# A change to a kernel

A Trainium2 kernel in raw Bass. Each change is traced through the code before it is run; then its result is given, and at the end why.

## The inputs

From the reference program:

~~~python
kernel_name = 'mk_seq_postln_d1_jaxref_r4_0c6e3d'
_drawn_inputs = setup_inputs
def setup_inputs(seed: int=0):
    np.random.seed(seed)
    _w = jnp.asarray
    def _L0_attn_setup():
        import jax, jax.numpy as jnp
        import numpy as np
        import math
        DIM = 256
        HEADS = 16
        HEAD_DIM = DIM // HEADS
        B, N = (1, 1024)
        key = jax.random.key(seed)
        k1, k2, k3, k4 = jax.random.split(key, 4)
        content = jax.random.normal(k1, (B, N, DIM), dtype=jnp.float32)
        Wq = jnp.eye(DIM, dtype=jnp.float32) + 0.02 * jax.random.normal(k2, (DIM, DIM), dtype=jnp.float32)
        Wk = jnp.eye(DIM, dtype=jnp.float32) + 0.02 * jax.random.normal(k3, (DIM, DIM), dtype=jnp.float32)
        Wv = jnp.eye(DIM, dtype=jnp.float32) + 0.02 * jax.random.normal(k4, (DIM, DIM), dtype=jnp.float32)
        return {'content': content, 'Wq': Wq, 'Wk': Wk, 'Wv': Wv}
    _L0_attn_in = _L0_attn_setup()
    def _L0_ffn_setup():
        import jax, jax.numpy as jnp
        import numpy as np
        import math
        DMODEL = 256
        DFF = 1024
        NUM_EXPERTS = 8
        TOPK = 2
        CAP_FACTOR = 1.25
        EPS = 1.1920929e-07
        def _trunc_normal(key, shape, fan_in, scale=1.0):
            std = scale * (1.0 / fan_in) ** 0.5
            return jax.random.truncated_normal(key, -2.0, 2.0, shape, jnp.float32) * std
        key = jax.random.key(seed)
        ks = jax.random.split(key, 5)
        return {'x': jax.random.normal(ks[0], (2, 512, DMODEL), jnp.float32), 'router_weight': _trunc_normal(ks[1], (NUM_EXPERTS, DMODEL), DMODEL), 'ff_pre_act_weight': _trunc_normal(ks[2], (NUM_EXPERTS, DFF, DMODEL), DMODEL), 'gate_weight': _trunc_normal(ks[3], (NUM_EXPERTS, DFF, DMODEL), DMODEL), 'ff_post_act_weight': _trunc_normal(ks[4], (NUM_EXPERTS, DMODEL, DFF), DFF)}
    _L0_ffn_in = _L0_ffn_setup()
    _d = {'L0_attn_content': _L0_attn_in['content'], 'L0_attn_Wq': _L0_attn_in['Wq'], 'L0_attn_Wk': _L0_attn_in['Wk'], 'L0_attn_Wv': _L0_attn_in['Wv'], 'L0_ffn_router_weight': _L0_ffn_in['router_weight'], 'L0_ffn_ff_pre_act_weight': _L0_ffn_in['ff_pre_act_weight'], 'L0_ffn_gate_weight': _L0_ffn_in['gate_weight'], 'L0_ffn_ff_post_act_weight': _L0_ffn_in['ff_post_act_weight']}
    _x0 = _d['L0_attn_content']
    _d['L0_attn_content'] = jax.random.normal(jax.random.fold_in(jax.random.key(seed), 1), (2, 2048, 256), dtype=_x0.dtype)
    del _x0
    return _d
def setup_inputs(seed=0):
    import zlib
    import numpy as np
    out = dict(_drawn_inputs(seed))
    spreads = {}
    factors = {}
    for name, (base, spread) in spreads.items():
        noise = np.random.default_rng([zlib.crc32(name.encode()), seed]).standard_normal(out[name].shape)
        drawn = base * np.exp(spread * noise) if base else spread * noise
        out[name] = jnp.asarray(drawn.astype(out[name].dtype))
    for name, factor in factors.items():
        out[name] = (out[name] * factor).astype(out[name].dtype)
    return out
~~~

## The kernel

This version passes the check below. Parts that the changes do not touch are left out, as marked.

~~~python
import concourse.bass as bass
from concourse import mybir
from contextlib import ExitStack
FP32 = mybir.dt.float32
BF16 = mybir.dt.bfloat16
FP32R = mybir.dt.float32r
I32 = mybir.dt.int32
U32 = mybir.dt.uint32
ALU = mybir.AluOpType
ACT = mybir.ActivationFunctionType
AX = mybir.AxisListType
P = 128
B, N, D = 2, 2048, 256
H, HD = 16, 16
T = B * N
NH = B * H
DC = D // P
TT = T // P
NT = N // P
BLK = 512
E, TOPK, F = 8, 2, 1024
FC = F // P
CAP = 1280
CT = CAP // P
GA = 512
GC = CAP - 2 * GA
NA, NC = GA // P, GC // P
NSLOT = E * CT
# ... lines 29 to 34 left out
NG = N // BLK
# ... lines 36 to 62 left out
GH = 4
NGP = NH // GH
GPB = H // GH
# ... lines 66 to 77 left out
SLOTS = score_slots()
NS = len(SLOTS)
# ... lines 80 to 101 left out
TURN_AT = (14, 35, 57, 93)
# ... lines 103 to 113 left out
    opened, last = set(), {}
# ... lines 115 to 137 left out
LW = 32
# ... lines 139 to 171 left out
        last = nc.vector.tensor_tensor(rstd, rstd, tmp, ALU.mult)
# ... lines 173 to 175 left out
def program(nc, x_tok, x_T, wq, wk, wv, wr_T, w1_T, wg_T, w2_T, out):
    ctx = ExitStack()
    with ctx:
        def sem(name):
            return ctx.enter_context(nc.semaphore(name))
        def sb(stack, name, shape, dt=FP32):
            return stack.enter_context(nc.sbuf_tensor(name, shape, dt))
        def ps(stack, name, shape, dt=FP32):
            return stack.enter_context(nc.psum_tensor(name, shape, dt))
# ... lines 185 to 189 left out
        ident = sb(ctx, "ident", [P, P])
        ones = sb(ctx, "ones", [P, P])
        before = sb(ctx, "before", [P, P])
        after = sb(ctx, "after", [P, 4, P])
        one_head = sb(ctx, "one_head", [P, DC, H], BF16)
        flag = sb(ctx, "flag", [1, 4], I32)
# ... lines 196 to 269 left out
        with ExitStack() as st, nc.Block() as block:
# ... lines 271 to 318 left out
            def _(sp):
# ... lines 320 to 337 left out
                for n in range(NB):
# ... lines 339 to 353 left out
                    b, cols = n // NG, slice(n % NG * BLK, (n % NG + 1) * BLK)
                    for i in range(2):
                        sp.wait_ge(proj_split, U + U * n + DC * (i + 1))
                        for s in range(3):
                            sp.dma_start(split_dram[i, s, b * D:(b + 1) * D, cols].rearrange("(c p) t -> p c t", p=P),
                                         parts[:, s, DC * i:DC * (i + 1), cols]).then_inc(parts_stored[n % NG], 16)
                    sp.wait_ge(v_read, 4 + 4 * (n + 1))
                    at = n % NG * 4 * VW
                    sp.dma_start(v_dram[b * GPB:(b + 1) * GPB, :, at:at + 4 * VW].rearrange("g p c -> p g c"),
                                 vst[:, n % NG].rearrange("p g t c -> p g (t c)")).then_inc(parts_stored[n % NG], 16)
# ... lines 364 to 367 left out
            def _(pe):
# ... lines 369 to 405 left out
                nc.tensor.matmul(proj[0:1, 0, 0:H], top[:], ident[0:H, 0:H], start=True, stop=True).then_inc(top_row, 1)
            @block.scalar
            def _(act):
                act.sem_inc(v_read, 4)
                def split_w(m):
                    act.wait_ge(w_loaded[m], 16)
                    nc.scalar.activation(w[0][:, m], w_in[:, m], ACT.Copy).then_inc(w_hi, 1)
                def split_x(n):
                    act.wait_ge(xT_loaded[n % XR], n // XR * 16 + 16)
                    for c in range(DC):
                        nc.scalar.activation(x[0][:, n % 2, c, :], xT[:, n % XR, c, :], ACT.Copy).then_inc(x_hi, 1)
                def one_block(b, i, j):
# ... lines 418 to 422 left out
                    cols = bass.ds(i * (2 * BLK) + j * BLK, BLK)
                    for u in range(U + 1):
                        at = i * (2 * U) + (b * (U * NB // B) + j * U + u)
                        if u < U:
                            act.wait_ge(proj_ready, at + 1)
                            nc.scalar.activation(sq[:, u, :], proj[:, u, :], ACT.Square).then_inc(sq_ready, 1)
                            nc.scalar.activation(parts[:, 0, u, cols], proj[:, u, :], ACT.Copy).then_inc(hi_ready, 1)
                        if u >= 1:
                            act.wait_ge(proj_read, at + U)
                            nc.scalar.activation(parts[:, 1, u - 1, cols], rest[:, (u - 1) % 2, :], ACT.Copy).then_inc(mid_ready, 1)
                    if (b, i, j) == (0, 0, 0):
                        act.wait_ge(none_ready, 4)
                    for t in range(4):
                        act.wait_ge(v_ready, i * 8 + (b * (4 * NB // B) + 4 * j + 2 * (t // 2) + 2))
                        nc.scalar.activation(vst[:, bass.ds(i * 2 + j, 1), :, t, :].rearrange("p o g (h c) -> p (o g) h c", c=HD + 1)[:, :, :, 0:HD],
                                             vps[:, t // 2, t % 2, :].rearrange("p (g h d) -> p g h d", g=GPB, h=GH),
                                             ACT.Copy).then_inc(v_read, 1)
# ... lines 440 to 447 left out
                nc.scalar.activation(shift[:, 1, 0:N - BLK], qn[:, 0:N - BLK], ACT.Identity, bias=k8[:], scale=0.125).then_inc(shift_ready, 1)
            @block.vector
            def _(dve):
# ... lines 451 to 460 left out
                def one_block(b, i, j):
# ... lines 462 to 474 left out
                    nc.vector.tensor_reduce(qm[:, bass.ds(i * 2 + j, 1)], norm[0:H, 0, :], AX.X, ALU.max).then_inc(norm_read, 1)
                    nc.vector.tensor_reduce(kn[:, bass.ds(i * 2 + j, 1)], norm[0:H, 1, :], AX.X, ALU.max).then_inc(norm_read, 1)
                    if not (b == B - 1 and i == (NB // B - 1) // 2 and j == 1):
                        copy_norms(bass.ds(i * (2 * BLK) + j * BLK, BLK))
                def copy_norms(cols):
                    nc.vector.tensor_copy(qn[:, cols], norm[0:H, 0, :]).then_inc(norm_read, 1)
# ... lines 481 to 504 left out
                nc.vector.tensor_scalar(flag[0:1, 0:1], topr[:], BOUND_MAX, None, ALU.is_gt).then_inc(flag_ready, 1)
                nc.vector.tensor_scalar(shift[:, 1, N - BLK:N], norm[0:H, 0, :], kmax[:], 0.125, ALU.add, ALU.mult).then_inc(shift_ready, 1)
# ... lines 507 to 509 left out
        with ExitStack() as st, nc.Block() as block:
# ... lines 511 to 543 left out
            def _(pe):
                pe.wait_ge(flag_ready, 1)
                loose = pe.value_load(flag[0:1, 0:1], min_val=0, max_val=1)
                with pe.If(loose > 0):
                    with pe.Fori(0, NH) as n:
# ... lines 549 to 556 left out
                        nc.tensor.matmul(m_ps[0:NT, 0:P], m_sb[:], ident[:], start=True, stop=True).then_inc(g_row, 1)
            @block.vector
            def _(dve):
                dve.wait_ge(flag_ready, 1)
                loose = dve.value_load(flag[0:1, 0:1], min_val=0, max_val=1)
# ... lines 562 to 574 left out
        scores_ready, exp_done, pv_done = sem("scores_ready"), sem("exp_done"), sem("pv_done")
        out_copied, out_turned, out_read = sem("out_copied"), sem("out_turned"), sem("out_read")
        x_summed, group_done, hidden_ready, hid_used, dve3 = sem("x_summed"), sem("group_done"), sem("hidden_ready"), sem("hid_used"), sem("dve3")
        x_loaded = sem("x_loaded")
        attn_added, st_ready = sem("attn_added"), sem("st_ready")
        wr_loaded, wr_summed, wc_ready = sem("wr_loaded"), sem("wr_summed"), sem("wc_ready")
        wc_cleared, first_scale, first_h = sem("wc_cleared"), sem("first_scale"), sem("first_h")
# ... lines 582 to 585 left out
        x_sb = ctx.enter_context(nc.sbuf_tensor("x_sb", [P, TT, D], FP32, side="right"))
        x_at = nc.sbuf_top
        def kept(name, shape, dt=FP32):
# ... lines 589 to 599 stand in the diff
            hidden = sb(st, "hidden", [P, GH, 4, P])
            o_sb = sb(st, "o_sb", [P, O_RING, BLK])
            num = sb(st, "num", [P, NT, GH, HD + 1])
            attn = sb(st, "attn", [P, NT, GH * HD])
            sums = sb(st, "sums", [P, 2, NT + 3, GH])
            den = sb(st, "den", [P, NT, GH])
# ... lines 606 to 611 stand in the diff
                sp.dma_start(wr[:], wr_T.rearrange("(c p) e -> p c e", p=P)).then_inc(wr_loaded, 16)
                for n in range(NG):
                    sp.wait_ge(parts_stored[n], 16 * 7 * B)
# ... lines 615 to 621 left out
                sp.dma_start(x_sb[:], x_tok.rearrange("(t p) d -> p t d", p=P)).then_inc(x_loaded, 16)
                sp.wait_ge(shift_stored[1], 16)
                for gg in range(2, NGP):
                    sp.wait_ge(scores_ready, (gg - 1) * NS)
# ... lines 626 to 630 left out
                sp.wait_ge(first_h, NT)
                sp.dma_start(h_view[:, 0:NT, :], x_sb[:, 0:NT, :]).then_inc(h_stored, 16)
                sp.dma_start(acc_view[:, 0:NT, :], x_sb[:, 0:NT, :]).then_inc(acc_stored, 16)
                sp.wait_ge(scores_ready, (NGP - 1) * NS)
                load_up(sp, 0)
            @block.gpsimd
            def _(pool):
                for n in range(NG):
                    pool.wait_ge(parts_stored[n], 16 * 7 * B)
                pool.memset(wc[:], 0.0).then_inc(wc_cleared, 1)
# ... lines 641 to 643 left out
                for gg in range(NGP - 1):
                    pool.wait_ge(group_done, gg + 1)
                    b, at = gg // GPB, gg % GPB * GH * HD
                    cols = x_sb[:, b * NT:(b + 1) * NT, at:at + GH * HD]
                    nc.gpsimd.tensor_tensor(cols, cols, attn[:], ALU.add).then_inc(attn_added, 1)
                    if gg == SCALE_GROUP - 1:
                        pool.wait_ge(first_scale, 1)
                        for t in range(NT):
                            nc.gpsimd.tensor_scalar(x_sb[:, t, :], x_sb[:, t, :], mean_a[:, t:t + 1], rstd_a[:, t:t + 1],
                                                    ALU.subtract, ALU.mult).then_inc(first_h, 1)
            @block.tensor
            def _(pe):
                def fill(gg, t):
                    kind, m, h = SLOTS[t]
                    j = gg % 2
                    if gg * NS + t >= S_RING:
                        pe.wait_ge(exp_done, gg * NS + t + 1 - S_RING)
# ... lines 661 to 677 left out
                def products(gg, m, i):
                    if i == 0:
                        pe.wait_ge(exp_done, gg * NS + AT["K", m, GH - 1] + 1)
                        if m == 0:
                            pe.wait_ge(v_loaded[gg % 2], 16 * (gg // 2 + 1))
                    for n, (g, k, at, col, w) in enumerate(PIECES_OF[m][i]):
# ... lines 684 to 686 left out
                        if first and gg * NG + g >= O_RING:
                            pe.wait_ge(out_read, gg * NG + g + 1 - O_RING)
# ... lines 689 to 693 left out
                def hide(gg, g, part):
                    if part == 0:
                        pe.wait_ge(hidden_ready, 2 * GH * (gg * NG + g + 1))
# ... lines 697 to 702 left out
                def turn(gg, g, _):
                    pe.wait_ge(out_copied, gg * NG + g + 1)
                    for q in range(4):
                        last = nc.tensor.transpose(o_ps[g % O_RING][:, q * P:(q + 1) * P], o_sb[:, g % O_RING, q * P:(q + 1) * P], ident[:])
                    last.then_inc(out_turned, 1)
                WORK = {"pv": products, "hide": hide, "turn": turn}
                def sum_router():
                    pe.wait_ge(wr_loaded, 16)
                    for c in range(DC):
                        last = nc.tensor.matmul(o_ps[1][:, 0:E], ones[:], wr[:, c, :], start=(c == 0), stop=(c == DC - 1), skip_group_check=True)
                    last.then_inc(wr_summed, 1)
                for gg in range(NGP + 1):
                    if gg < NGP:
# ... lines 716 to 720 left out
                    for t in range(NS):
                        if gg == 0 and t == AT["K", 1, 1]:
                            pe.wait_ge(a_loaded[1], 16 * A_DMAS)
                        if gg < NGP:
                            fill(gg, t)
                        for back, work, x, i in AFTER[t]:
                            if 0 <= gg - back < NGP:
# ... lines 728 to 733 stand in the diff
                    for t, (kind, m, h) in enumerate(SLOTS):
                        src = scores[t % S_RING]
                        act.wait_ge(scores_ready, gg * NS + t + 1)
                        if kind == "K":
                            if h == 0 and gg * NK + m >= 2:
                                act.wait_ge(pv_done, gg * NK + m - 1)
                                if m - 2 in DIAG:
                                    act.wait_ge(hidden_ready, 2 * GH * (gg * NG + DIAG.index(m - 2) + 1))
                            w = sum(u[3] for u in KT[m])
                            dst = probs[:, m % 2 * GH + h, 0:w]
                        else:
# ... lines 745 to 747 left out
                            if n == 0:
                                for k in range(NG):
                                    act.wait_ge(parts_stored[k], 16 * 7 * B)
# ... lines 751 to 756 stand in the diff
                def mask(gg, g, h):
                    m = DIAG[g]
                    if h == 0 and gg * NG + g >= 1:
                        dve.wait_ge(hid_used, gg * NG + g)
                    dve.wait_ge(exp_done, gg * NS + AT["K", m, h] + 1)
                    tile = probs[:, m % 2 * GH + h, :]
                    three = tile.rearrange("p (r c) -> p r c", c=BLK)[:, :, 0:P]
# ... lines 764 to 766 left out
                def sum_up(gg, n, _):
                    m, h = QUERIES[n]
                    at = gg * NQS + n
                    if at == 0:
                        dve.wait_ge(fills_ready, 2)
                        dve.wait_ge(parts_stored[NG - 1], 16 * 7 * B)
                    dve.wait_ge(exp_done, gg * NS + AT["Q", m, h] + 1)
# ... lines 774 to 776 left out
                def take(gg, g, _):
                    if g + 1 < NG:
                        dve.wait_ge(hid_used, gg * NG + g + 1)
                    else:
                        dve.wait_ge(pv_done, (gg + 1) * NK)
                    nc.vector.tensor_copy(o_sb[:, g % O_RING, :], o_ps[g % O_RING][:]).then_inc(out_copied, 1)
                def gather(gg, g, _):
                    if g == 0 and gg:
                        dve.wait_ge(group_done, gg)
                    dve.wait_ge(out_turned, gg * NG + g + 1)
                    turned = o_ps[g % O_RING][:].rearrange("p (q h c) -> p q h c", q=4, h=GH)[:, :, :, 0:HD + 1]
                    nc.vector.tensor_copy(num[:, 4 * g:4 * g + 4, :, :], turned).then_inc(out_read, 1)
                def finish(gg, _, __):
                    if gg:
                        dve.wait_ge(attn_added, gg)
                    dve.wait_ge(x_summed, (gg + 1) * NQS)
                    dve.wait_ge(out_read, (gg + 1) * NG)
# ... lines 794 to 816 left out
                for gg in range(NGP):
                    for back, work, x, i in DVE_ORDER:
                        if 0 <= gg - back < NGP:
# ... lines 820 to 826 left out
                        if gg >= GPB and back == 0 and work == "sum" and x % 4 == 3 and measured < NT:
                            if measured == 0:
                                dve.wait_ge(attn_added, GPB)
                            nc.vector.bn_stats(stats[:, measured, :], x_sb[:, measured, :]).then_inc(st_ready, 1)
# ... lines 831 to 833 left out
                last = NGP - 1
                sum_up(last, NQS - 2, 0)
                take(last, NG - 1, 0)
                sum_up(last, NQS - 1, 0)
                gather(last, NG - 1, 0)
                finish(last, 0, 0)
                dve.wait_ge(group_done, NGP)
                cols = x_sb[:, NT:TT, (GPB - 1) * GH * HD:GPB * GH * HD]
                nc.vector.tensor_tensor(cols, cols, attn[:], ALU.add).then_inc(attn_added, 1)
# ... lines 843 to 858 stand in the diff
        w1_hi, w1_split, w2_hi, w2_split = sem("w1_hi"), sem("w1_split"), sem("w2_hi"), sem("w2_split")
        xt_ready, xt_hi, xt_split = sem("xt_ready"), sem("xt_hi"), sem("xt_split")
        y_cleared, row_set = sem("y_cleared"), sem("row_set")
# ... lines 862 to 872 left out
        LASTJ = 1
        TURN_AT_F = 4
        BEFORE = slice(0, TT + NA + NC)
# ... lines 876 to 880 left out
        with ExitStack() as st, nc.Block() as block:
            assert nc.sbuf_base == att_at
# ... lines 883 to 889 left out
            slot_row = sb(st, "slot_row", [P, NSLOT], U32)
            slot_w = sb(st, "slot_w", [P, NSLOT])
            row = [sb(st, f"row{j}", [P, CT], U32) for j in range(2)]
# ... lines 893 to 897 left out
            hT = [sb(st, f"hT{j}", [P, DC, GT * P]) for j in range(2)]
            lT = sb(st, "lT", [P, B, GB * P])
# ... lines 900 to 925 left out
            in_q = [sb(st, f"in_q{j}", [P, OHP, NSLOT]) for j in range(2)]
            marks = [sb(st, f"marks{j}", [P, OHP, 2, NSLOT]) for j in range(2)]
# ... lines 928 to 935 left out
            def over_old(where, name, shape, dt):
# ... lines 937 to 940 left out
                t = nc.alloc_sbuf_tensor_at(name, shape, dt, offset=spot[where])
# ... lines 942 to 947 left out
            mid = [over_old("route", f"mid{j}", [P, GA], FP32) for j in range(2)]
            assert spot["x"] <= x_at + 4 * TT * D and spot["route"] <= nc.sbuf_base
            xt_ps = [ps(st, f"xt_ps{j}", [P, GA]) for j in range(2)]
# ... lines 951 to 957 stand in the diff
            list_ps = y_ps[:, 3, 0:2 * NSLOT]
            last_ps = [y_ps[:, 0, :], xt_ps[0][:, 0:D], y_ps[:, 2, :], xt_ps[1][:, 0:D]]
# ... lines 960 to 963 left out
            ALL = slice(0, TT)
            def of_batch(b):
                return slice(b * NT, (b + 1) * NT)
# ... lines 967 to 970 left out
            def of_piece(n):
                k, part = PIECES[n]
                return k, slice(part * OHP, (part + 1) * OHP)
# ... lines 974 to 993 left out
            def _(sp):
                def load_down(sp, e):
                    sp.dma_start(raw2[:], w2_T[bass.ds(e, 1)].rearrange("o (c p) d -> p (o c) d", p=P)).then_inc(r2_loaded, 16)
                load_down(sp, 0)
                sp.wait_ge(h_by_act, NT)
                sp.dma_start(h_view[:, of_batch(1), :], x_sb[:, of_batch(1), :]).then_inc(h_stored, 16)
                sp.dma_start(acc_view[:, of_batch(1), :], x_sb[:, of_batch(1), :]).then_inc(acc_stored, 16)
# ... lines 1001 to 1009 left out
                sp.wait_ge(added, 16 * CT * (E - 1))
# ... lines 1011 to 1021 left out
                sp.wait_ge(rows_stored, 16 * CT)
            @block.gpsimd
            def _(pool):
                pool.iota(ids_i[:], pattern=[[P, TT]], base=-T, channel_multiplier=1).then_inc(iota_ready, 1)
# ... lines 1026 to 1034 left out
                for j in range(2):
                    pool.memset(y[j][:, 2 * NA:CT, :], 0.0).then_inc(y_cleared, 1)
                def split_down(i, j):
                    pool.wait_ge(r2_loaded, count(16, i, j, 16))
# ... lines 1039 to 1058 stand in the diff
                            pool.indirect_dma_start(out=others[:, t, :], out_offset=None, in_=acc_dram[:, :],
                                                    in_offset=bass.IndirectOffsetOnAxis(ap=row[LASTJ][:, t:t + 1], axis=0),
                                                    bounds_check=T - 1, oob_is_err=False).then_inc(acc_of_rows[n], 16)
                    def scatter(tiles):
                        for t in tiles:
                            pool.indirect_dma_start(out=out[:, :], out_offset=bass.IndirectOffsetOnAxis(ap=row[LASTJ][:, t:t + 1], axis=0),
                                                    in_=y[LASTJ][:, t, :], in_offset=None, bounds_check=T - 1,
                                                    oob_is_err=False).then_inc(rows_stored, 16)
                    fetch_acc(range(NA), 0)
                    fetch_acc(range(2 * NA, CT), 1)
# ... lines 1069 to 1077 left out
                    scatter(range(2 * NA, CT))
                    for tiles in LAST_TILES:
                        pool.wait_ge(row_by_dve, tiles[-1] + 1)
                        scatter(range(NA + tiles[0], NA + tiles[-1] + 1))
                def body(i, j, prep):
# ... lines 1083 to 1089 stand in the diff
                                                    in_=y[j][:, t, :], in_offset=None, bounds_check=T - 1, oob_is_err=False,
                                                    compute_op=ALU.add).then_inc(added, 16)
                    pool.wait_ge(y_done, count(2 * NA, i, j, 2 * NA))
# ... lines 1093 to 1096 left out
                    add(range(2 * NA, CT))
# ... lines 1098 to 1102 left out
                    pool.wait_ge(added, count(16 * CT, i, j, 16 * CT))
                    pool.sem_inc(expert_over, 1)
                experts(pool, body)
            def prefix_products(tiles):
                flat = keep[:, tiles, :].rearrange("p t e -> p (t e)")
                nc.tensor.matmul(pf_ps[:, 0, tiles, :].rearrange("p t e -> p (t e)"), before[:], flat, start=True, stop=True, skip_group_check=True)
# ... lines 1109 to 1134 stand in the diff
                        pe.wait_ge(wgt_ready, OHP * (n + 1))
                    for t in range(OHP):
# ... lines 1137 to 1153 stand in the diff
                    list_piece(n, 0)
                pe.wait_ge(over_ready, 1)
                too_many = pe.value_load(flag[0:1, 1:2], min_val=0, max_val=1)
                with pe.If(too_many > 0):
# ... lines 1158 to 1167 left out
                def turn(j, g):
                    for c in range(DC):
                        for t in range(NA):
                            last = nc.tensor.transpose(xt_ps[c][:, t * P:(t + 1) * P], xin[j][:, g * NA + t, c * P:(c + 1) * P], ident[:])
                        last.then_inc(xt_ready, 1)
                def up(n, f, x, cols):
                    for k in range(2):
                        for c in range(DC):
                            for a, b in PAIRS:
                                last = nc.tensor.matmul(up_ps[n % 2][:, k, 0:cols.stop - cols.start], wup[a][:, k, c, f * P:(f + 1) * P], x[b][:, c, cols],
# ... lines 1178 to 1193 left out
                def body(i, j, prep):
# ... lines 1195 to 1197 left out
                    for g in range(2):
                        if g == 1:
                            with pe.If(has > 0):
                                pe.wait_ge(mul_done, count(2 * FC, i, j, FC + 2))
                                pe.wait_ge(c_xt_split, before_it * DC + DC)
                                for f in range(FC):
                                    if f >= 2:
                                        pe.wait_ge(c_mul_done, before_it * FC + (f - 1))
                                    up(f, f, xTC, slice(0, GC)).then_inc(c_up_ready, 1)
# ... lines 1207 to 1211 left out
                        for f in range(FC):
                            if g == 0 and f == TURN_AT_F:
                                pe.wait_ge(xrest_loaded[j], i * (16 * (CT - NA)) + 16 * (CT - NA))
                                turn(j, 1)
                            pe.wait_ge(mul_done, count(2 * FC, i, j, g * FC + f + 1))
                            up(f, f, xT, slice(g * GA, (g + 1) * GA)).then_inc(up_ready, 1)
# ... lines 1218 to 1245 left out
            def _(act):
                def turn_hi(i, j, g):
                    for c in range(DC):
                        act.wait_ge(xt_ready, count(4, i, j, g * DC + c + 1))
                        nc.scalar.activation(xT[0][:, c, g * GA:(g + 1) * GA], xt_ps[c][:], ACT.Copy).then_inc(xt_hi, 1)
                def split_up(i, j):
                    act.wait_ge(r1_loaded, count(32, i, j, 32))
                    for n in range(2 * DC):
                        split_up_piece(n)
                def split_up_piece(n):
                    k, c = n // DC, n % DC
# ... lines 1257 to 1268 stand in the diff
                    if n >= 2:
                        act.wait_ge(list_ready, n - 1)
# ... lines 1271 to 1284 stand in the diff
                act.wait_ge(logit_off, 1)
                nc.scalar.activation(probs[:], work[:], ACT.Exp).then_inc(p_exp, 1)
                for t in range(NT + NT // 4, TT):
# ... lines 1288 to 1304 left out
                of_act += [(row_tile, t) for t in [*range(NA), *range(2 * NA, CT)]]
                def body(i, j, prep):
                    for g in range(2):
                        if g == 1:
                            has, before_it = extra(act, i, j)
                            with act.If(has > 0):
                                for c in range(DC):
                                    act.wait_ge(c_xt_ready, before_it * DC + (c + 1))
                                    nc.scalar.activation(xTC[0][:, c, :], xt_ps[c][:, 0:GC], ACT.Copy).then_inc(c_xt_hi, 1)
                                for f in range(FC + 1):
# ... lines 1315 to 1319 left out
                                    if f >= 1:
                                        act.wait_ge(c_mul_done, before_it * FC + f)
                                        nc.scalar.activation(mid2[0][:, f - 1, 0:GC], mid[(f - 1) % 2][:, 0:GC], ACT.Copy).then_inc(c_mid_hi, 1)
                        for f in range(FC + 1):
# ... lines 1324 to 1327 left out
                            if f >= 1:
                                act.wait_ge(mul_done, count(2 * FC, i, j, g * FC + f + 2))
                                nc.scalar.activation(mid2[0][:, f - 1, :], mid[(f - 1) % 2][:], ACT.Copy).then_inc(mid_hi, 1)
# ... lines 1331 to 1346 left out
            def _(dve):
                link = chain(dve, dve4)
                link.skip(links_before[0])
                def measure_h():
                    tiles = of_batch(1)
                    dve.wait_ge(attn_added, NGP)
                    for t in range(NT, TT):
                        nc.vector.bn_stats(stats[:, t, :], x_sb[:, t, :]).then_inc(st_ready, 1)
# ... lines 1355 to 1389 left out
                def mark(n, round):
# ... lines 1391 to 1396 left out
                    nc.vector.tensor_tensor(in_q[n % 2][:], each(upward[:, 0:NSLOT], tiles), wide(at_q[:, k, tiles], NSLOT), ALU.is_equal).then_inc(eq_ready, 1)
# ... lines 1398 to 1401 left out
                    nc.vector.tensor_tensor(marks[n % 2][:, :, 0, :], in_q[n % 2][:], wide(ids[:, tiles], NSLOT), ALU.mult).then_inc(id_ready, 1)
                def route():
# ... lines 1404 to 1406 left out
                    dve.wait_ge(lg_ready, 1)
# ... lines 1408 to 1410 left out
                    dve.wait_ge(lg_ready, 2)
# ... lines 1412 to 1433 left out
                def split_up(i, j):
                    for n in range(2 * DC):
                        k, c = n // DC, n % DC
                        dve.wait_ge(w1_hi, count(4, i, j, n + 1))
                        nc.vector.tensor_tensor(wup[1][:, k, c, :], raw1[:, k, c, :], wup[0][:, k, c, :].bitcast(FP32), ALU.subtract).then_inc(w1_split, 1)
                measure_h()
                route()
                link(nc.vector.tensor_scalar(big[0][:], total[0:1, :], float(2 * GA), None, ALU.is_gt))
# ... lines 1442 to 1447 left out
                nc.vector.tensor_tensor(more_before[:], src[:], big[0][:], ALU.subtract).then_inc(more_ready, 1)
                link(nc.vector.tensor_reduce(over[:], total[:], AX.X, ALU.max))
                nc.vector.tensor_scalar(flag[0:1, 1:2], over[0:1, :], float(CAP), None, ALU.is_gt).then_inc(over_ready, 1)
# ... lines 1451 to 1460 stand in the diff
                    link5(nc.vector.tensor_tensor(wm[:], pick[0][:], wide(wgt[:, 0, :]), ALU.mult))
                    link5(nc.vector.tensor_tensor(work[:], pick[1][:], wide(wgt[:, 1, :]), ALU.mult))
                    link5(nc.vector.tensor_tensor(wm[:], wm[:], work[:], ALU.add))
# ... lines 1464 to 1467 left out
                    with dve.Fori(0, TAU_BITS) as i:
# ... lines 1469 to 1477 left out
                        nc.vector.scalar_tensor_tensor(step_i[:], cand_ps, float(CAP), bit_f[:], ALU.is_ge, ALU.mult).then_inc(dve5, 1)
# ... lines 1479 to 1490 left out
                    link5(nc.vector.scalar_tensor_tensor(wm[:], pos[:], float(CAP), keep[:], ALU.is_lt, ALU.mult))
                    nc.vector.tensor_tensor(keep[:], work[:], wm[:], ALU.add).then_inc(keep_ready, 1)
                    prefixes(link5, 3, ALL)
                    link5(nc.vector.scalar_tensor_tensor(pos[:], pos[:], -float(E * CAP), keep[:], ALU.add, ALU.mult))
                    link5(nc.vector.tensor_scalar(pos[:], pos[:], float(E * CAP), None, ALU.add))
# ... lines 1496 to 1500 left out
                    places(link5, ALL)
                    dve.wait_ge(places_ready, 2)
# ... lines 1503 to 1510 stand in the diff
                def split_down(i, j):
                    dve.wait_ge(w2_hi, count(1, i, j, 1))
                    nc.vector.tensor_tensor(w2[1][:], raw2[:], w2[0][:].bitcast(FP32), ALU.subtract).then_inc(w2_split, 1)
                def turn_lo(i, j, g):
                    for c in range(DC):
                        dve.wait_ge(xt_hi, count(4, i, j, g * DC + c + 1))
                        cols = slice(g * GA, (g + 1) * GA)
                        nc.vector.tensor_tensor(xT[1][:, c, cols], xt_ps[c][:], xT[0][:, c, cols].bitcast(FP32), ALU.subtract).then_inc(xt_split, 1)
# ... lines 1519 to 1566 left out
                def body(i, j, prep):
                    dve.wait_ge(expert_over, i * 2 + (j + 1))
                    nc.vector.tensor_copy(wt2[j][:], slot_w[:, bass.ds((i * 2 + j) * CT, CT)]).then_inc(wt_set, 1)
                    dve.wait_ge(wt_set, i * 2 + (j + 2))
                    for g in range(2):
                        if g == 1:
                            with dve.If(has > 0):
# ... lines 1574 to 1586 left out
                                for t in range(NC):
                                    leave(j, 2 * NA + t, y_ps[:, t, :], prep).then_inc(c_y_done, 1)
# ... lines 1589 to 1634 left out
                        for t in range(NA):
                            leave(j, g * NA + t, y_ps[:, t, :], prep).then_inc(y_done, 1)
# ... lines 1637 to 1661 left out
~~~

## The check

Each version is built for the chip and then run in the instruction-level simulator with its race detector on. The run must end, and the outputs must be finite and agree with the reference within bounds. A version can fail by a data race, a semaphore race, a deadlock, NaN or inf, wrong values, a read of memory that it has not written, or a refusal by the build. The simulator fills memory that was never written with NaN and refuses most reads of bytes that still belong to an earlier tile.

## Change 1, to the kernel above

~~~diff
--- before.py
+++ after.py
@@ -589,11 +589,46 @@
             return ctx.enter_context(nc.sbuf_tensor(name, shape, dt, side="right"))
         wr, wc = kept("wr", [P, DC, E]), kept("wc", [P, DC, LW])
         mean_a, var_a, rstd_a, half_a, tmp_a = (kept(f"{x}_a", [P, NT]) for x in ("mean", "var", "rstd", "half", "tmp"))
+        lT_0 = kept("lT_0", [P, NT // 4 * P])
         links_before = []
+        hT_ready, hT_by_act, lT_ready, lT_copied, lg_ready = sem("hT_ready"), sem("hT_by_act"), sem("lT_ready"), sem("lT_copied"), sem("lg_ready")
+        GT = 4
+        GB = NT // GT
+        NGR = B * GB
+        def turn_tokens(pe, g, hT_ps):
+            if g >= 2:
+                pe.wait_ge(hT_by_act, DC * (g - 1))
+            for c in range(DC):
+                for t in range(GT):
+                    last = nc.tensor.transpose(hT_ps[g % 2][:, c, t * P:(t + 1) * P], x_sb[:, GT * g + t, c * P:(c + 1) * P], ident[:])
+                last.then_inc(hT_ready, 1)
+        def logits(pe, g, hT, lT_ps):
+            pe.wait_ge(hT_by_act, DC * (g + 1))
+            cols = slice(g % GB * P, (g % GB + 1) * P)
+            for c in range(DC):
+                for t in range(GT):
+                    last = nc.tensor.matmul(lT_ps[LW * t:LW * (t + 1), cols], wc[:, c, :], hT[g % 2][:, c, t * P:(t + 1) * P],
+                                            start=(c == 0), stop=(c == DC - 1), skip_group_check=True)
+            last.then_inc(lT_ready, 1)
+        def by_token(pe, b, lT, lg_ps):
+            pe.wait_ge(lT_copied, b + 1)
+            for n in range(GB):
+                last = nc.tensor.transpose(lg_ps[:, n * P:(n + 1) * P], lT[:, n * P:(n + 1) * P], ident[:])
+            last.then_inc(lg_ready, 1)
+        def copy_hT(act, g, hT, hT_ps):
+            if g >= 2:
+                act.wait_ge(lT_ready, g - 1)
+            for c in range(DC):
+                act.wait_ge(hT_ready, DC * g + c + 1)
+                nc.scalar.activation(hT[g % 2][:, c, :], hT_ps[g % 2][:, c, :], ACT.Copy).then_inc(hT_by_act, 1)
+        def copy_lT(act, b, lT, lT_ps):
+            act.wait_ge(lT_ready, GB * (b + 1))
+            nc.scalar.activation(lT, lT_ps, ACT.Copy).then_inc(lT_copied, 1)
         with ExitStack() as st, nc.Block() as block:
             probs = sb(st, "probs", [P, P_RING, KSPAN])
             probs_at = nc.sbuf_base - 4 * P_RING * KSPAN
             expq = sb(st, "expq", [P, X_RING, KSPAN])
+            aq1_at = nc.sbuf_base
             aq = [aq0, sb(st, "aq1", [P, GH, N], BF16)]
             ak = [ak0, sb(st, "ak1", [P, GH, N], BF16)]
             v4 = [v4_0, sb(st, "v4_1", [P, VCOLS])]
@@ -606,6 +641,9 @@
             inv = sb(st, "inv", [P, NT, GH])
             scores = [ps(st, f"scores{j}", [P, KSPAN]) for j in range(S_RING)]
             o_ps = [ps(st, f"o_ps{j}", [P, BLK]) for j in range(O_RING)]
+            hT_a = [nc.alloc_sbuf_tensor_at(f"hT_a{j}", [P, DC, GT * P], FP32, offset=aq1_at + 4 * j * DC * GT * P) for j in range(2)]
+            hT_ps_a = [scores[j][:, BLK:(1 + DC) * BLK].rearrange("p (c t) -> p c t", c=DC) for j in range(2)]
+            lT_ps_a = o_ps[0][:]
             @block.sync
             def _(sp):
                 load_columns(sp, aq[0], ak[0], slice(1, GH), slice(BLK, N), a_loaded[1])
@@ -728,6 +766,15 @@
                                 WORK[work](gg - back, x, i)
                         if (gg, t) == (0, 10):
                             sum_router()
+                        if (gg, t) == (NGP, TURN_AT[NG - 1] - NS - 1):
+                            pe.wait_ge(first_h, NT)
+                            pe.wait_ge(exp_done, NGP * NS)
+                            turn_tokens(pe, 0, hT_ps_a)
+                pe.wait_ge(out_read, NGP * NG - 1)
+                for g in range(1, GB + 1):
+                    if g < GB:
+                        turn_tokens(pe, g, hT_ps_a)
+                    logits(pe, g - 1, hT_a, lT_ps_a)
             @block.scalar
             def _(act):
                 for gg in range(NGP):
@@ -751,6 +798,9 @@
                             w = sum(u[3] for u in QT[m])
                             dst = expq[:, n % X_RING, 0:w]
                         nc.scalar.activation(dst, src[:, 0:w], ACT.Exp, scale=HD ** -0.5).then_inc(exp_done, 1)
+                for g in range(GB):
+                    copy_hT(act, g, hT_a, hT_ps_a)
+                copy_lT(act, 0, lT_0[:], lT_ps_a)
             @block.vector
             def _(dve):
                 LINKS = 3
@@ -843,16 +893,12 @@
         att.close()
         dve5 = sem("dve5")
         scale_found, h_by_act = sem("scale_found"), sem("h_by_act")
-        hT_ready, hT_by_act, lT_ready, lT_copied, lg_ready = sem("hT_ready"), sem("hT_by_act"), sem("lT_ready"), sem("lT_copied"), sem("lg_ready")
         logit_off, p_exp = sem("logit_off"), sem("p_exp")
         iota_ready, keep_ready, prefix_ready = sem("iota_ready"), sem("keep_ready"), sem("prefix_ready")
         over_ready, cand_ready, cand_count = sem("over_ready"), sem("cand_ready"), sem("cand_count")
         places_ready, eq_ready, id_ready, wgt_ready, list_ready = (sem("places_ready"), sem("eq_ready"), sem("id_ready"), sem("wgt_ready"),
                                                                    sem("list_ready"))
         lists_read, more_ready = sem("lists_read"), sem("more_ready")
-        GT = 4
-        GB = NT // GT
-        NGR = B * GB
         PIECES = [(k, part) for part in range(TT // OHP) for k in range(TOPK)]
         NP = len(PIECES)
         xin_loaded, xrest_loaded = ([sem(f"{s}_loaded{j}") for j in range(2)] for s in ("xin", "xrest"))
@@ -951,7 +997,7 @@
             up_ps = [ps(st, f"up_ps{j}", [P, 2, GA]) for j in range(2)]
             y_ps = ps(st, "y_ps", [P, 4, D])
             hT_ps = up_ps
-            lT_ps = [y_ps[:, 2 * b:2 * b + 2, :].rearrange("p a d -> p (a d)") for b in range(B)]
+            lT_ps = y_ps[:, 2:4, :].rearrange("p a d -> p (a d)")
             lg_ps = [xt_ps[b][:].rearrange("p (t k) -> p t k", k=LW)[:, :, 0:E] for b in range(B)]
             pf_ps = y_ps[:, 0:2, :].rearrange("p a d -> p (a d)").rearrange("p (k t e) -> p k t e", k=2, e=E)
             cand_ps = y_ps[:, 2, 0:E]
@@ -1039,20 +1085,22 @@
                     pool.sem_inc(pool_went_on, 1)
                     nc.gpsimd.tensor_copy(w2[0][:], raw2[:]).then_inc(w2_hi, 1)
                 split_down(0, 0)
-                def fetch(j, e, rows_set):
+                def set_rows(j, e, rows_set):
                     nc.gpsimd.tensor_copy(row[j][:], slot_row[:, bass.ds(e * CT, CT)]).then_inc(row_set, 1)
                     pool.wait_ge(row_set, rows_set)
                     pool.sem_inc(pool_went_on, 1)
+                def fetch(j, rows):
                     for tiles, done in ((range(NA), xin_loaded[j]), (range(NA, CT), xrest_loaded[j])):
                         for t in tiles:
                             pool.indirect_dma_start(out=xin[j][:, t, :], out_offset=None, in_=h_dram[:, :],
-                                                    in_offset=bass.IndirectOffsetOnAxis(ap=row[j][:, t:t + 1], axis=0),
+                                                    in_offset=bass.IndirectOffsetOnAxis(ap=rows[:, t:t + 1], axis=0),
                                                     bounds_check=T - 1, oob_is_err=False).then_inc(done, 16)
                 pool.wait_ge(y_cleared, 2)
                 pool.wait_ge(h_stored, 16 * B)
                 pool.wait_ge(acc_stored, 16 * B)
                 pool.wait_ge(lists_read, 1)
-                fetch(0, 0, 1)
+                fetch(0, slot_row[:, 0:CT])
+                set_rows(0, 0, 1)
                 def last_rows():
                     def fetch_acc(tiles, n):
                         for t in tiles:
@@ -1083,7 +1131,8 @@
                     if not prep:
                         last_rows()
                         return
-                    fetch(1 - j, i * 2 + (j + 1), i * 2 + (j + 2))
+                    set_rows(1 - j, i * 2 + (j + 1), i * 2 + (j + 2))
+                    fetch(1 - j, row[1 - j])
                     def add(tiles):
                         for t in tiles:
                             pool.indirect_dma_start(out=acc_dram[:, :], out_offset=bass.IndirectOffsetOnAxis(ap=row[j][:, t:t + 1], axis=0),
@@ -1109,26 +1158,6 @@
                 return nc.tensor.matmul(pf_ps[:, 1, tiles, :].rearrange("p t e -> p (t e)"), ones[:], flat, start=True, stop=True, skip_group_check=True)
             @block.tensor
             def _(pe):
-                def turn_tokens(g):
-                    if g >= 2:
-                        pe.wait_ge(hT_by_act, DC * (g - 1))
-                    for c in range(DC):
-                        for t in range(GT):
-                            last = nc.tensor.transpose(hT_ps[g % 2][:, c, t * P:(t + 1) * P], x_sb[:, GT * g + t, c * P:(c + 1) * P], ident[:])
-                        last.then_inc(hT_ready, 1)
-                def logits(g):
-                    pe.wait_ge(hT_by_act, DC * (g + 1))
-                    b, cols = g // GB, slice(g % GB * P, (g % GB + 1) * P)
-                    for c in range(DC):
-                        for t in range(GT):
-                            last = nc.tensor.matmul(lT_ps[b][LW * t:LW * (t + 1), cols], wc[:, c, :], hT[g % 2][:, c, t * P:(t + 1) * P],
-                                                    start=(c == 0), stop=(c == DC - 1), skip_group_check=True)
-                    last.then_inc(lT_ready, 1)
-                def by_token(b):
-                    pe.wait_ge(lT_copied, b + 1)
-                    for n in range(GB):
-                        last = nc.tensor.transpose(xt_ps[b][:, n * P:(n + 1) * P], lT[:, b, n * P:(n + 1) * P], ident[:])
-                    last.then_inc(lg_ready, 1)
                 def list_piece(n, round):
                     pe.wait_ge(id_ready, n + 1 + round * NP)
                     if round == 0:
@@ -1137,17 +1166,15 @@
                         last = nc.tensor.matmul(list_ps, in_p[n % 2][:, t, :], marks[n % 2][:, t, :, :].rearrange("p v s -> p (v s)"),
                                                 start=(n == 0 and t == 0), stop=(t == OHP - 1), skip_group_check=True)
                     last.then_inc(list_ready, 1)
-                pe.wait_ge(first_h, NT)
-                for g in range(NGR + 1):
+                pe.wait_ge(attn_added, NGP)
+                for g in range(GB, NGR + 1):
+                    if g < NGR:
+                        turn_tokens(pe, g, hT_ps)
                     if g == GB:
-                        pe.wait_ge(attn_added, NGP)
-                    if g < NGR:
-                        turn_tokens(g)
-                    if g > 0:
-                        logits(g - 1)
-                    if g == GB + 1:
-                        by_token(0)
-                by_token(1)
+                        by_token(pe, 0, lT_0, xt_ps[0])
+                    else:
+                        logits(pe, g - 1, hT, lT_ps)
+                by_token(pe, 1, lT[:, 1, :], xt_ps[1])
                 pe.wait_ge(keep_ready, 1)
                 prefix_products(ALL).then_inc(prefix_ready, 1)
                 for n in range(NP):
@@ -1257,12 +1284,6 @@
                     nc.scalar.activation(wup[0][:, k, c, :], raw1[:, k, c, :], ACT.Copy).then_inc(w1_hi, 1)
                 def normalise_h(t):
                     nc.scalar.activation(x_sb[:, t, :], x_sb[:, t, :], ACT.Identity, bias=nbias[:, t:t + 1], scale=rstd[:, t:t + 1]).then_inc(h_by_act, 1)
-                def copy_hT(g):
-                    if g >= 2:
-                        act.wait_ge(lT_ready, g - 1)
-                    for c in range(DC):
-                        act.wait_ge(hT_ready, DC * g + c + 1)
-                        nc.scalar.activation(hT[g % 2][:, c, :], hT_ps[g % 2][:, c, :], ACT.Copy).then_inc(hT_by_act, 1)
                 def weights(n):
                     k, tiles = of_piece(n)
                     act.wait_ge(eq_ready, n + 1)
@@ -1271,14 +1292,9 @@
                     for t in range(OHP):
                         nc.scalar.activation(marks[n % 2][:, t, 1, :], in_q[n % 2][:, t, :], ACT.Copy,
                                              scale=kept_w[:, k, tiles.start + t:tiles.start + t + 1]).then_inc(wgt_ready, 1)
-                def copy_lT(b):
-                    act.wait_ge(lT_ready, GB * (b + 1))
-                    nc.scalar.activation(lT[:, b, :], lT_ps[b], ACT.Copy).then_inc(lT_copied, 1)
-                for g in range(NGR):
-                    copy_hT(g)
-                    if g == GB:
-                        copy_lT(0)
-                copy_lT(1)
+                for g in range(GB, NGR):
+                    copy_hT(act, g, hT, hT_ps)
+                copy_lT(act, 1, lT[:, 1, :], lT_ps)
                 act.wait_ge(scale_found, 1)
                 for t in range(NT, NT + NT // 4):
                     normalise_h(t)
@@ -1451,10 +1467,10 @@
                 dve.wait_ge(places_ready, 1)
                 for n in range(NP):
                     mark(n, 0)
-                split_up(0, 0)
-                dve.wait_ge(more_ready, 1)
-                dve.wait_ge(over_ready, 1)
-                too_many = dve.value_load(flag[0:1, 1:2], min_val=0, max_val=1)
+                    if n == 1:
+                        dve.wait_ge(more_ready, 1)
+                        dve.wait_ge(over_ready, 1)
+                        too_many = dve.value_load(flag[0:1, 1:2], min_val=0, max_val=1)
                 dve.wait_ge(list_ready, NP)
                 with dve.If(too_many > 0):
                     link5 = chain(dve, dve5)
@@ -1503,8 +1519,9 @@
                     for n in range(NP):
                         mark(n, 1)
                     dve.wait_ge(list_ready, 2 * NP)
+                nc.vector.tensor_scalar(slot_row[:], list_ps[:, 0:NSLOT], float(T), None, ALU.add).then_inc(lists_read, 1)
                 nc.vector.tensor_copy(slot_w[:], list_ps[:, NSLOT:2 * NSLOT]).then_inc(wt_set, 1)
-                nc.vector.tensor_scalar(slot_row[:], list_ps[:, 0:NSLOT], float(T), None, ALU.add).then_inc(lists_read, 1)
+                split_up(0, 0)
                 dve.sem_inc(mul_done, 2)
                 dve.sem_inc(mid_split, 2)
                 dve.sem_inc(y_done, NA)
~~~

### Trace

1. The hunks, in order.
- 589: adds `lT_0` [128, 512] fp32 on the right side; moves five semaphores, `GT`, `GB`, `NGR` and five helpers ahead of the attention block; records `aq1_at`.
- 606: `hT_a[0..1]` placed by `alloc_sbuf_tensor_at` from `aq1_at`; `hT_ps_a` = columns 512:1536 of `scores[0..1]`; `lT_ps_a` = `o_ps[0]`.
- 728: PE turns and multiplies token groups 0 to 3 at the end of attention.
- 751: ACT copies those groups, then `lT_ps_a` into `lT_0`.
- 843: removes the moved names.
- 951: `lT_ps` becomes `y_ps[:, 2:4]`.
- 1039, 1083: `fetch` splits into `set_rows` and `fetch`; the first fetch indexes `slot_row` directly.
- 1109, 1137, 1257, 1271: the expert block's PE and ACT handle groups 4 to 7 only.
- 1451, 1503: DVE loads `too_many` after mark 1; `slot_row` is written before `slot_w`; `split_up(0, 0)` moves after both.

2. Shapes and space. NT = 16, GB = 4, NGR = 8, NGP = 8, NG = 4. Each `hT_a[j]` is 2 × 512 × 4 = 4096 bytes, at offsets 0 and 4096. `aq1` is 4 × 2048 × 2 = 16384 bytes, so both lie inside it. `lT_0` adds 2048 bytes; the SBUF total cannot be formed. `three = tile.rearrange("p (r c) -> p r c", c=BLK)` fits a KSPAN of three banks, so 512:1536 is two whole banks; KSPAN itself is left out. Every matmul and transpose writes 128 fp32 columns inside one bank, and outputs start at partitions 0, 32, 64, 96 as before.

3. Does the first turn overwrite scores that ACT still reads? `pe.wait_ge(exp_done, NGP * NS)` covers every Exp. The trigger is `93 - NS - 1`; NS is left out, and the slot must lie in `range(NS)`, which needs 47 ≤ NS ≤ 92. The epilogue shows the last turn falling into trip gg = NGP, which agrees. `first_h` ≥ 16 orders the read of `x_sb` tiles 0 to 15 after Pool's normalising; later Pool adds go to batch 1. Can the waits hang? All fills are issued in gg ≤ 7. The Exps of group 7 wait on `pv_done` two key tiles back and on `hidden_ready`; placed one slot before the last turn, the wait follows the products that `take(last, 3)` needs. `AFTER` is left out, but the slot arithmetic points to no cycle.

4. Does ACT's write of `hT_a` meet PE's reads of `aq1`? Group 7 uses j = 1, so its fills read `aq1`. ACT's copy follows `hT_ready` ≥ 1, raised after PE waited for all Exps, each of which waited on `scores_ready` of its fill. The last load of `aq1` (gg = 7) was awaited by PE before those fills. `logits` reads `hT_a` only after `hT_by_act` ≥ 2(g+1), so the bytes are written under the new name first. That order holds.

5. Counts by hand. PE: turn(0) raises `hT_ready` to 2; turn(1) to 4; logits(0) waits `hT_by_act` 2; turn(2) waits 2 (slot 0 copied); logits(1) waits 4; turn(3) waits 4; logits(2) 6; logits(3) 8, `lT_ready` = 4. ACT: copy(2) waits `lT_ready` 1 before refilling `hT_a[0]`, copy(3) waits 2; `copy_lT` waits 4. For bank use, ACT reads c = 0 of a score tile while PE writes c = 1, the next bank. No count disagrees.

6. Is `o_ps[0]` free for logits? With O_RING = 2, query block g = 2 of group 7 is the last user; its gather makes `out_read` = 7 × 4 + 3 = 31, and PE waits `NGP * NG - 1` = 31. Block g = 3 uses `o_ps[1]`, a different tile, turned before the new loop while DVE gathers it. O_RING is left out; `o_ps[1]` in `sum_router` and three-bank score tiles leave room for two. With O_RING = 2 the wait closes it. The Trainium skill, PSUM — Partial Sum Buffer, says the first matmul of a group clears the written-bits over its bank on the quadrants it writes: within one g each t opens in its own quadrant, c = 1 adds, and the next g starts after the group has finished. ACT reads all 128 × 512 elements, all written by then.

7. Is `wc` written before the moved read? `logits` reads `wc[:, c, :]`, now inside the attention block. The new PE code waits on `first_h`, `exp_done`, `out_read` and `hT_by_act`, not on `wc_ready`. Before the change the read sat in a later block, and no printed PE line waits on `wc_ready`. The writer of `wc` is DVE or Pool code that follows `wc_cleared` and `wr_summed`, and `sum_router` runs at (0, 10). Those lines are left out. If the write is an early DVE instruction, then `out_read` ≥ 31 from later DVE instructions carries the order. The printed lines neither show the fault nor close it; this stays open.

8. The expert block. Semaphores start at `hT_ready` 8, `hT_by_act` 8, `lT_ready` 4, `lT_copied` 1. turn(4) waits `attn_added` 8 and `hT_by_act` 6; by_token(0) waits `lT_copied` 1 and reads `lT_0`, which is kept and written. turn(5) waits 8, logits(4) waits 10, turn(6) waits 10, logits(7) waits 16. ACT copy(4) waits `lT_ready` 3 and `hT_ready` 9; copy(6) waits `lT_ready` 5, the reader of `hT[0]`. `copy_lT` waits 8. `lT[:, 0]` is no longer read. `lT_0` is a handle sliced in `by_token`, a legal operand. The PSUM tiles here are new allocations over attention banks; ACT's last attention read raised `lT_copied`, and the block boundary lies between, as for every earlier reuse.

9. Removed waits. `pe.wait_ge(first_h, NT)` moved with its reads; groups 4 to 7 read tiles 16 to 31 after `attn_added` 8, now before the loop. ACT's `normalise_h` overwrites those tiles after `copy_lT(1)`, hence after all turns.

10. Pool. `fetch(0, slot_row[:, 0:CT])` follows `lists_read` ≥ 1, raised by the `slot_row` write itself. The index column is uint32 [128, 1], like `row`. `slot_row` has no later printed writer. `row[0]` is set and awaited through `row_set` before `add` uses it. In the body `set_rows` then `fetch` keeps the old order.

11. DVE. `more_ready` and `over_ready` are DVE's own earlier increments, so the waits at n = 1 are met. `too_many` is a register used after the loop; `mark` between uses no printed register. Both `list_ps` reads are on DVE after `list_ready`. Does PE rewrite that bank while `slot_w` is still being copied? PE's first `up` waits on `mul_done`, and the `y_ps` writes need products that DVE makes later, with `w1_split` raised after both copies. `split_up` waits `w1_hi`, which ACT raises in its own stream; moving it later only relaxes it, and PE's wait on `w1_split` comes in the expert body, after the lists.

12. Weighing. No printed line gives a certain fault. The riskiest new access closed on the printed lines is the logits write into `o_ps[0]`, closed by `pe.wait_ge(out_read, NGP * NG - 1)`. The open point is the `wc` read of step 7, a possible data race, with SBUF space a smaller one. The forecast is a pass, held with moderate confidence.

Verdict before the run: it passes the check (chance of passing: 62 in 100).

### Result

The version passed the check. It also gave the right result on a Trainium2 chip.

## Why change 1 passed

A near version read memory that it had not written, or went out of bounds:

~~~text
RuntimeError: Attempt to read data for psum tensor xt_ps0 (id: 10) accessed memory that's potentially conflicting with
  - scores0 (line 184, 
~~~

From that version to this one:

~~~diff
--- before.py
+++ after.py
@@ -590,4 +590,5 @@
         wr, wc = kept("wr", [P, DC, E]), kept("wc", [P, DC, LW])
         mean_a, var_a, rstd_a, half_a, tmp_a = (kept(f"{x}_a", [P, NT]) for x in ("mean", "var", "rstd", "half", "tmp"))
+        lT_0 = kept("lT_0", [P, NT // 4 * P])
         links_before = []
         hT_ready, hT_by_act, lT_ready, lT_copied, lg_ready = sem("hT_ready"), sem("hT_by_act"), sem("lT_ready"), sem("lT_copied"), sem("lg_ready")
@@ -642,7 +643,6 @@
             o_ps = [ps(st, f"o_ps{j}", [P, BLK]) for j in range(O_RING)]
             hT_a = [nc.alloc_sbuf_tensor_at(f"hT_a{j}", [P, DC, GT * P], FP32, offset=aq1_at + 4 * j * DC * GT * P) for j in range(2)]
-            lT_a = nc.alloc_sbuf_tensor_at("lT_a", [P, GB * P], FP32, offset=aq1_at + 8 * DC * GT * P)
             hT_ps_a = [scores[j][:, BLK:(1 + DC) * BLK].rearrange("p (c t) -> p c t", c=DC) for j in range(2)]
-            lT_ps_a, first_lg = o_ps[0][:], scores[0][:, 0:BLK]
+            lT_ps_a = o_ps[0][:]
             @block.sync
             def _(sp):
@@ -776,5 +776,4 @@
                         turn_tokens(pe, g, hT_ps_a)
                     logits(pe, g - 1, hT_a, lT_ps_a)
-                by_token(pe, 0, lT_a, first_lg)
             @block.scalar
             def _(act):
@@ -802,5 +801,5 @@
                 for g in range(GB):
                     copy_hT(act, g, hT_a, hT_ps_a)
-                copy_lT(act, 0, lT_a[:], lT_ps_a)
+                copy_lT(act, 0, lT_0[:], lT_ps_a)
             @block.vector
             def _(dve):
@@ -1172,5 +1171,7 @@
                     if g < NGR:
                         turn_tokens(pe, g, hT_ps)
-                    if g > GB:
+                    if g == GB:
+                        by_token(pe, 0, lT_0, xt_ps[0])
+                    else:
                         logits(pe, g - 1, hT, lT_ps)
                 by_token(pe, 1, lT[:, 1, :], xt_ps[1])
~~~

The delicate place is the hand-over of batch 0's logits across the block boundary. The attention block ends with `copy_lT(act, 0, lT_0[:], lT_ps_a)`, into `lT_0 = kept("lT_0", ...)`, an SBUF tensor that outlives the block. The expert block then runs `by_token(pe, 0, lT_0, xt_ps[0])`: four transposes of 128 columns fill all 512 columns of `xt_ps[0]` under its own name, and DVE's `route` waits with `dve.wait_ge(lg_ready, 1)`; the read of the view `lg_ps[0]` is not among the printed lines.

The near version lacked that call. It ran `by_token(pe, 0, lT_a, first_lg)` with `first_lg` = `scores[0][:, 0:BLK]`, and its expert loop had only `if g > GB:`. It relied on `xt_ps0` being allocated over the bytes of `scores0`. The message names exactly that pair: a read of `xt_ps0` conflicting with `scores0`; the reader is likely DVE through `lg_ps[0]`.

The rule is the simulator's, stated in the check: it refuses most reads of bytes that still belong to an earlier tile, so for those reads the bytes must be written under a tensor's own name before they are read through it. The Trainium skill, PSUM — Partial Sum Buffer, says PSUM data persists until overwritten, so the near version might have read the intended values on a chip, if `xt_ps0` lay exactly over `scores[0][:, 0:BLK]`; the message shows only an overlap, and no such run is shown.

Inside attention, `pe.wait_ge(out_read, NGP * NG - 1)` (8 × 4 − 1 = 31) keeps the logits off `o_ps[0]` until its last gather, and `pe.wait_ge(exp_done, NGP * NS)` frees the score tiles.

The trace in hindsight. The forecast was right. Steps 3 to 6 and 8 decided it; the counts (31; 8, 8, 4, 1; waits 6, 8, 10, 16) recount correctly. Step 8 noted that `by_token(0)` reads `lT_0`, "kept and written", which is the line the near version lacked, but it did not follow `xt_ps[0]` to its reader `lg_ps[0]`, and step 12 ranked `o_ps[0]` as the riskiest access instead.

Steps 2, 3 and 6 rested on inferred values of left-out constants (KSPAN, NS, `AFTER`, O_RING); step 7 rested on left-out lines, and so did step 4's claim that PE awaited the last load of `aq1` and step 11's claim about where PE waits on `w1_split`. The result settles the open doubts: the race detector reported nothing on `wc`, the build found room for `lT_0`, and the trigger slot was reached.

To carry over. When work moves from one block into an earlier one, list every value that crosses the boundary and check that it travels in a tensor that outlives the block, and that each tensor of the later block, such as `xt_ps[0]`, is still written under its own name before its first read.
